# A change to a kernel

A Trainium2 kernel in Tile. Each change is traced through the code before it is run; then its result is given, and at the end why.

## The inputs

The reference program's inputs, by name, type and shape:

~~~text
x: float32 [64, 128, 256]
ctx_1024: float32 [64, 128, 256]
L0_xattn_Wq: float32 [256, 16]
L0_xattn_bq: float32 [16]
L0_xattn_Wout: float32 [256, 256]
L0_xattn_bout: float32 [256]
L0_ffn_w_gate: float32 [704, 256]
L0_ffn_w_up: float32 [704, 256]
L0_ffn_w_down: float32 [256, 704]
~~~

## The kernel

This version passes the check below. Parts that the changes do not touch are left out, as marked.

~~~python
from contextlib import ExitStack
import numpy as np
import concourse.bass as bass
import concourse.bacc as bacc
import concourse.tile as tile
from concourse import mybir
from concourse.bass_utils import run_bass_kernel_spmd
from concourse.masks import make_identity
from concourse._compat import with_exitstack
F32 = mybir.dt.float32
F16 = mybir.dt.float16
BF16 = mybir.dt.bfloat16
I32 = mybir.dt.int32
I16 = mybir.dt.int16
U16 = mybir.dt.uint16
AF = mybir.ActivationFunctionType
ALU = mybir.AluOpType
AX = mybir.AxisListType
PSUM = bass.MemoryType.PSUM
P = 128
D = 256
NF = 704
NB = NF // 16
XB = D // 16
EPS = 1e-5
TINY = 1e-12
XS = 1024.0
MAGIC_PAT = 1.5 * 2.0**29
MAGIC_TWO = 1.5 * 2.0**24
NEG = -3.0e38
GAP = {"PE": 0, "V": 127, "A": 143, "G": 100, "SP": 0}
CROSS = 200
LOOK = 120
class Ring:
    def __init__(self, pool, name, shape, dt, bufs):
        self.pool, self.name, self.shape, self.dt, self.bufs = pool, name, shape, dt, bufs
        self.made = []
    def new(self):
        b = Buf(self, len(self.made))
        self.made.append(b)
        return b
class Buf:
    def __init__(self, ring, n):
        self.ring, self.n, self.ops, self.tile = ring, n, [], None
    @property
    def t(self):
        if self.tile is None:
            r = self.ring
            self.tile = r.pool.tile(r.shape, r.dt, tag=r.name, bufs=r.bufs, name=f"{r.name}_{self.n}")
        return self.tile
class Op:
    __slots__ = ("eng", "cost", "fn", "deps", "succ", "dl", "lat", "n", "left", "end", "bufs", "after")
class Order:
    def __init__(self):
        self.ops, self.last_w, self.readers, self.free, self.rings = [], {}, {}, dict.fromkeys(GAP, 0.0), []
    def ring(self, pool, name, shape, dt, bufs=1):
        r = Ring(pool, name, shape, dt, bufs)
        self.rings.append(r)
        return r
    def op(self, eng, cost, fn, r=(), w=(), dl=1e9, lat=0, after=()):
        o = Op()
        o.eng, o.cost, o.fn, o.dl, o.lat, o.n = eng, cost, fn, dl, lat, len(self.ops)
        o.deps, o.succ, o.end, o.bufs, o.after = set(), [], None, set(), set(after)
        for k in r:
            if k in self.last_w:
                o.deps.add(self.last_w[k])
        for k in w:
            if k in self.last_w:
                o.deps.add(self.last_w[k])
            o.deps.update(self.readers.get(k, ()))
        for k in r:
            self.readers.setdefault(k, set()).add(o)
        for k in w:
            self.last_w[k] = o
            self.readers[k] = set()
        for k in (*r, *w):
            b = k[0] if isinstance(k, tuple) else k
            if isinstance(b, Buf) and b not in o.bufs:
                o.bufs.add(b)
                b.ops.append(o)
        o.deps.discard(o)
        self.ops.append(o)
        return o
    def emit(self):
        for ring in self.rings:
            for b in ring.made:
                first = b.ops[0]
                if b.n:
                    first.after.add(ring.made[b.n - 1].ops[0])
                if b.n >= ring.bufs:
                    first.deps.update(ring.made[b.n - ring.bufs].ops)
                first.deps.discard(first)
        self.rings = []
        todo = self.ops
        for o in todo:
            o.left = 0
            for d in o.deps | o.after:
                if d.end is None:
                    d.succ.append(o)
                    o.left += 1
        order, stack, left = [], [o for o in todo if not o.left], {o: o.left for o in todo}
        while stack:
            o = stack.pop()
            order.append(o)
            for s in o.succ:
                left[s] -= 1
                if not left[s]:
                    stack.append(s)
        assert len(order) == len(todo)
        for o in reversed(order):
            for s in o.succ:
                o.dl = min(o.dl, s.dl - self.gap(o, s) - s.cost)
        avail = {e: [] for e in GAP}
        for o in todo:
            if not o.left:
                avail[o.eng].append(o)
        for _ in range(len(todo)):
            best = None
            for e, lst in avail.items():
                if lst:
                    at = min(max(self.free[e], self.ready(o)) for o in lst)
                    if best is None or at < best[0]:
                        best = (at, e)
            at, e = best
            lst = avail[e]
            o = min(
                (o for o in lst if max(self.free[e], self.ready(o)) <= at + LOOK), key=lambda o: (o.dl, o.n)
            )
            lst.remove(o)
            o.end = max(self.free[e], self.ready(o)) + o.cost
            self.free[e] = o.end
            o.fn()
            for s in o.succ:
                s.left -= 1
                if not s.left:
                    avail[s.eng].append(s)
        self.ops = []
    @staticmethod
    def gap(d, o):
        return d.lat + (GAP[o.eng] if d.eng == o.eng and not d.lat else CROSS)
    def ready(self, o):
        return max((d.end + self.gap(d, o) for d in o.deps), default=0.0)
@with_exitstack
def xattn_ffn(ctx: ExitStack, tc: tile.TileContext, x, xt, cx, wq, bq, wo, bo, wgu, wd, out):
    nc = tc.nc
    PE, V, A, G, SP = nc.tensor, nc.vector, nc.scalar, nc.gpsimd, nc.sync
    const = ctx.enter_context(tc.tile_pool(name="const", bufs=1))
    res = ctx.enter_context(tc.tile_pool(name="res", bufs=1))
    S = Order()
    op = S.op
    WgH = res.tile([P, 2, 11, P], F16, name="WgH")
    WgL = res.tile([P, 2, 11, P], F16, name="WgL")
    WdH = res.tile([P, 2, 11, P], F16, name="WdH")
    WdL = res.tile([P, 2, 6, P], F16, name="WdL")
    O = [res.tile([P, D + 1], F32, name=f"O{g}") for g in range(4)]
    MT = res.tile([P, P], F32, name="MT")
    ident = const.tile([P, P], F32, name="ident")
    make_identity(nc, ident)
    ones = const.tile([P, P], F32, name="ones")
    V.memset(ones, 1.0)
    onesm = const.tile([P, P], F32, name="onesm")
    V.memset(onesm, 1.0 / D)
    sel = const.tile([P, 48], F32, name="sel")
    V.memset(sel, 0.0)
    V.memset(sel[:, 16:17], 1.0 / D)
    c_half = const.tile([P, 1], F32, name="c_half")
    V.memset(c_half, 0.5)
    c_mhalf = const.tile([P, 1], F32, name="c_mhalf")
    V.memset(c_mhalf, -0.5)
    c_eps = const.tile([P, 1], F32, name="c_eps")
    V.memset(c_eps, EPS)
    pidx = const.tile([P, 1], I32, name="pidx")
    G.iota(pidx, pattern=[[0, 1]], base=0, channel_multiplier=1)
    bits_i = const.tile([P, 7], I32, name="bits_i")
    bits = const.tile([P, 7], U16, name="bits")
# ... lines 176 to 178 left out
    gscale = const.tile([P, 1], F32, name="gscale")
    dscale = const.tile([P, 1], F32, name="dscale")
    htiny = const.tile([P, 1], F32, name="htiny")
    uh = const.tile([P, 1], F32, name="uh")
    ug = const.tile([P, 1], F32, name="ug")
    ud = const.tile([P, 1], F32, name="ud")
    warm = const.tile([P, 1], F32, name="warm")
    A.activation(warm, c_half, AF.Sqrt)
    Xi = S.ring(res, "Xi", [P, 4, D], F32, 2)
    X = [Xi.new() for _ in range(2)]
    def load_x(q):
        op("SP", 1460, lambda: SP.dma_start(X[q].t, x[:, q]), w=[(X[q], i) for i in range(4)], lat=1900)
    def skew(W, key, **kw):
        for k in range(7):
            s = 64 >> k
            n = P + s - 1
            op(
                "V",
                220,
                lambda k=k, s=s, n=n: V.copy_predicated(
                    W[:, 0:n], bits[:, k : k + 1].broadcast_to([P, n]), W[:, s : s + n]
                ),
                w=[key],
                **kw,
            )
    def snap1(c):
        V.tensor_scalar(c.bitcast(I16), c.bitcast(I16), MAGIC_PAT, MAGIC_PAT, ALU.add, ALU.subtract)
    def snap2(c):
        V.tensor_scalar(c, c, MAGIC_TWO, MAGIC_TWO, ALU.add, ALU.subtract)
    SLOT = 5450.0
    LC = 3
    MARGIN = 2
    LOADS = "x0 wq bq x1 x2 x3 x4 x5 x6 x7 wg x8 x9 x10 x11 wd c0 x12 x13 x14 x15 c1 c2 c3 c4 wo bo c5 c6 c7 X0 X1"
    TO = 66000.0
    TG = 80000.0
    TW = 62000.0
    def x_rings(pool, tag, n, bufs, many):
        def xr(name, shape, dt, nb=None):
            return S.ring(pool, f"{name}{tag}", shape, dt, min(nb or bufs, many))
        return {
            "neg": xr("neg", [P, n], F32),
            "ssq": xr("ssq", [P, n], F32),
            "cc": xr("cc", [P, n, D], F32, 3),
            "junk": xr("junk", [P, D], BF16, 1),
            "am": xr("am", [P, n, XB], F32),
            "y": xr("y", [P, n], F32),
            "t": xr("tt", [P, n], F32),
            "rz": xr("rz", [P, n, XB], F32),
            "shb": xr("shb", [P, n, XB], BF16),
            "s16": xr("s16", [P, 2, n, XB], F16),
            "z": xr("z", [P, n, D], F32),
            "k": xr("k", [P, n, D], I16),
            "c": xr("c", [P, n, D], BF16),
            "xhl": xr("xhl", [P, n, 2, D], F16),
            "xT": xr("xT", [P, n, 4, P], F16, 4),
        }
    xT_of = {}
    def x_stage(R, q, i0, nt, fast, due):
        g, hq = q % 4, q // 4
        T = {k: r.new() for k, r in R.items()}
        Xq = X[q]
        tiles = range(nt)
        sh = [P, nt, XB]
        def sub(k):
            return T[k].t[:, 0:nt]
        def add(lo, hi):
            def f():
                v = Xq.t[:, i0 + lo : i0 + hi]
                e = V if fast else G
                e.tensor_tensor(v, v, O[g][:, 0:D].unsqueeze(1).broadcast_to([P, hi - lo, D]), ALU.add)
            n = hi - lo
            op(
                "V" if fast else "G",
                (60 + 270 * n) if fast else 576 * n,
                f,
                r=[("O", g)],
                w=[(Xq, i0 + i) for i in range(lo, hi)],
            )
        op(
            "V",
            131,
            lambda: V.tensor_scalar(
                sub("neg"), MT[:, 32 * g + 4 * hq + i0 : 32 * g + 4 * hq + i0 + nt], O[g][:, D : D + 1], -1.0, ALU.add, ALU.mult
            ),
            r=[("O", g), "MT"],
            w=[T["neg"]],
        )
        step = 1 if nt == 1 else 2
        for lo in range(0, nt, step):
            add(lo, lo + step)
        for i in tiles:
            op(
                "A",
                400,
                lambda i=i: A.activation(
                    T["cc"].t[:, i], Xq.t[:, i0 + i], AF.Identity, bias=T["neg"].t[:, i : i + 1]
                ),
                r=[(Xq, i0 + i), T["neg"]],
                w=[(T["cc"], i)],
            )
        for i in tiles:
            op(
                "A",
                400,
                lambda i=i: A.activation(
                    T["junk"].t, T["cc"].t[:, i], AF.Square, accum_out=T["ssq"].t[:, i : i + 1]
                ),
                r=[(T["cc"], i)],
                w=[T["ssq"], T["junk"]],
            )
        ccs = [(T["cc"], i) for i in tiles]
        op(
            "V",
            60 + 270 * nt,
            lambda: V.tensor_reduce(
                sub("am"),
                sub("cc").rearrange("p t (j b) -> p t b j", b=XB),
                AX.X,
                ALU.max,
                apply_absolute_value=True,
            ),
            r=ccs,
            w=[T["am"]],
        )
        ssq, y, t = (lambda: sub("ssq")), (lambda: sub("y")), (lambda: sub("t"))
        if fast:
            op(
                "A",
                300,
                lambda: A.activation(t(), ssq(), AF.Sqrt, bias=c_eps, scale=1.0 / D),
                r=[T["ssq"], "tbl"],
                w=[T["t"]],
            )
            op("V", 75, lambda: V.reciprocal(y(), t()), r=[T["t"]], w=[T["y"]])
            op("V", 72, lambda: V.tensor_scalar(t(), t(), TINY / 4.0, None, ALU.mult), w=[T["t"]])
        else:
            op("V", 72, lambda: V.tensor_scalar(ssq(), ssq(), 1.0 / D, EPS, ALU.mult, ALU.add), w=[T["ssq"]])
            op(
                "V",
# ... lines 318 to 322 left out
            op(
                "V",
                72,
                lambda: V.tensor_scalar(
                    y().bitcast(I32), y().bitcast(I32), -1.0, float(0x5F3759DF), ALU.mult, ALU.add
                ),
                w=[T["y"]],
            )
            for _ in range(3):
# ... lines 332 to 338 left out
                op("V", 73, lambda: V.tensor_tensor(t(), t(), ssq(), ALU.mult), r=[T["ssq"]], w=[T["t"]])
                op(
                    "V",
                    73,
                    lambda: V.scalar_tensor_tensor(y(), t(), 1.5, y(), ALU.add, ALU.mult),
                    r=[T["t"]],
                    w=[T["y"]],
# ... lines 346 to 353 left out
        op(
            "V",
            120,
            lambda: V.scalar_tensor_tensor(
                sub("am"), sub("am"), 1.0 / 24.0, t().unsqueeze(2).broadcast_to(sh), ALU.mult, ALU.max
            ),
            r=[T["t"]],
            w=[T["am"]],
        )
        op("V", 60 + 102 * nt, lambda: V.reciprocal(sub("rz"), sub("am")), r=[T["am"]], w=[T["rz"]])
        op(
            "V",
            130,
            lambda: V.scalar_tensor_tensor(
                sub("am"), sub("am"), XS, y().unsqueeze(2).broadcast_to(sh), ALU.mult, ALU.mult
            ),
            r=[T["y"]],
            w=[T["am"]],
        )
        def s16(e):
            return T["s16"].t[:, e, 0:nt]
        op("A", 147, lambda: A.copy(sub("shb"), sub("am")), r=[T["am"]], w=[T["shb"]])
        op("A", 147, lambda: A.copy(s16(0), sub("shb")), r=[T["shb"]], w=[(T["s16"], 0)])
        op(
            "V",
            130,
            lambda: V.tensor_tensor(s16(1), sub("am"), s16(0), ALU.subtract),
            r=[T["am"], (T["s16"], 0)],
            w=[(T["s16"], 1)],
        )
        for i in tiles:
            def zf(i=i):
                (V if fast else G).tensor_tensor(
                    T["z"].t[:, i].rearrange("p (j b) -> p j b", b=XB),
                    T["cc"].t[:, i].rearrange("p (j b) -> p j b", b=XB),
                    T["rz"].t[:, i].unsqueeze(1).broadcast_to([P, 16, XB]),
                    ALU.mult,
                )
            op("V" if fast else "G", 330 if fast else 687, zf, r=[(T["cc"], i), T["rz"]], w=[(T["z"], i)])
        n = nt * D
        op(
            "A",
            190 + 0.83 * n,
            lambda: A.activation(sub("k"), sub("z"), AF.Identity, bias=c_half),
            r=[(T["z"], i) for i in tiles],
            w=[T["k"]],
        )
        op(
            "A",
            190 + 0.83 * n,
            lambda: A.activation(sub("c"), sub("k"), AF.Identity, bias=c_mhalf),
            r=[T["k"]],
            w=[T["c"]],
        )
        op("V", 70 + 0.26 * n, lambda: snap1(sub("c")), w=[T["c"]])
        op("V", 70 + 0.26 * n, lambda: snap2(sub("c")), w=[T["c"]])
        for e in range(2):
            op(
                "V",
                70 + 0.52 * n,
                lambda e=e: V.tensor_tensor(
                    T["xhl"].t[:, 0:nt, e].rearrange("p t (j b) -> p t j b", b=XB),
                    sub("c").rearrange("p t (j b) -> p t j b", b=XB),
                    s16(e).unsqueeze(2).broadcast_to([P, nt, 16, XB]),
                    ALU.mult,
                ),
                r=[T["c"], (T["s16"], e)],
                w=[(T["xhl"], e)],
            )
        op(
            "SP",
            450 * nt,
            lambda: SP.dma_start_transpose(
                sub("xT").rearrange("p t k n -> p (t k) n"), sub("xhl").rearrange("p t e n -> p (t e n)")
            ),
            r=[(T["xhl"], 0), (T["xhl"], 1)],
            w=[T["xT"]],
            lat=1900,
            dl=due - 2000,
        )
        for i in tiles:
            xT_of[4 * q + i0 + i] = (T["xT"], i)
    R1 = x_rings(res, "i", 1, 2, 2)
    ctx.enter_context(tc.manual_schedule())
    with ExitStack() as ph1:
        rp = ph1.enter_context(tc.tile_pool(name="rp", bufs=1))
        wp = ph1.enter_context(tc.tile_pool(name="wp", bufs=1))
        pp = ph1.enter_context(tc.tile_pool(name="pp", bufs=1, space=PSUM))
        Wg = wp.tile([P, 11, D], F32, name="Wg")
        Wdn = wp.tile([P, 2, NF], F32, name="Wdn")
        Wq = wp.tile([P, 2, 32], F32, name="Wq")
        Bq = wp.tile([P, 1], F32, name="Bq")
        Wo = wp.tile([P, 2, D + 1], F32, name="Wo")
        Bo = wp.tile([P, D + 1], F32, name="Bo")
        pss = pp.tile([P, 512], F32, name="pss")[:, 0:P]
        pmn = pp.tile([P, 512], F32, name="pmn")[:, 0:P]
        pg = pp.tile([P, 512], F32, name="pg")[:, 0:P]
        r_m = S.ring(pp, "pm", [P, 512], F32, 2)
        r_q = S.ring(pp, "pq", [P, 512], F32, 1)
        r_c = S.ring(pp, "pk", [P, 512], F32, 1)
        r_v = S.ring(pp, "pv", [P, 512], F32, 1)
        r_xt = S.ring(rp, "xt", [P, 2, 512], F32, 8)
        r_s = S.ring(rp, "s", [P, 512], F32, 6)
        r_sq = S.ring(rp, "xsq", [P, 2, 512], F32, 5)
# ... lines 458 to 475 left out
        prev, at = (), 0.0
        for n in LOADS.split():
            cost, w, f = loads[n]
            prev = (op("SP", cost, f, w=w, lat=1900, dl=at, after=prev),)
            at += cost
        qT = wp.tile([P, 16, 16, 8], F32, name="qT")
        kT = wp.tile([P, 16, P], F32, name="kT")
        Vn = wp.tile([P, 4, 16, 16], F32, name="Vn")
        def qv(hq):
            return qT[:, 4 * hq : 4 * hq + 4].rearrange("p h b r -> p (h b r)")
        xss, xsqs = {}, {}
        for i in range(16):
# ... lines 488 to 490 left out
            m = r_m.new()
            op("G", 1225, lambda b=b, s=s: G.tensor_tensor(s.t, b.t[:, 0], b.t[:, 1], ALU.add), r=[b], w=[s])
            op("PE", 860, lambda s=s, m=m: PE.matmul(m.t, onesm, s.t, start=True, stop=True), r=[s], w=[m])
            op(
                "V",
                1135,
                lambda b=b, m=m: V.tensor_tensor(
                    b.t, b.t, m.t.unsqueeze(1).broadcast_to([P, 2, 512]), ALU.subtract
                ),
                r=[m],
                w=[b],
            )
            op("A", 950, lambda b=b, u=u: A.activation(u.t, b.t, AF.Square), r=[b], w=[u])
            op("G", 1225, lambda u=u: G.tensor_tensor(u.t[:, 0], u.t[:, 0], u.t[:, 1], ALU.add), w=[u])
            if i % 4 == 3:
                hq = i // 4
                qs = [4 * hq + g for g in range(4)]
                def tiled(dst, lhs, src, first, last):
                    for g in range(4):
                        PE.matmul(
                            dst[32 * g : 32 * g + 32],
                            lhs,
                            src(g),
                            start=first,
                            stop=last,
                            tile_position=(0, 32 * g),
                            skip_group_check=True,
                        )
                def row(k):
                    return sel[:, 16 - k : 48 - k]
                def f_mean(hq=hq):
                    for h in range(4):
                        k = 4 * hq + h
                        tiled(pmn, row(k), lambda g: xss[4 * hq + g].t[:, h * P : (h + 1) * P], k == 0, k == 15)
                def f_q(hq=hq, pq=None):
                    for kt in range(2):
                        tiled(pq.t, Wq[:, kt], lambda g: xts[4 * hq + g].t[:, kt], kt == 0, kt == 1)
                def f_ss(hq=hq):
                    for h in range(4):
                        k = 4 * hq + h
                        tiled(pss, row(k), lambda g: xsqs[4 * hq + g].t[:, 0, h * P : (h + 1) * P], k == 0, k == 15)
# ... lines 532 to 536 left out
        rstd = wp.tile([P, P], F32, name="rstd")
        mrow = wp.tile([P, P], F32, name="mrow")
        op("A", 250, lambda: A.activation(rstd, pss, AF.Sqrt, bias=c_eps), r=["pss"], w=["rstd", "tbl"])
        op("A", 1300, lambda: A.activation(warm, c_half, AF.Exp), w=["tbl"], dl=0.0)
        op("V", 880, lambda: V.reciprocal(rstd, rstd), w=["rstd"])
        for hq in range(4):
            pR = r_m.new()
            def f_R(hq=hq, pR=pR):
                for h in range(4):
                    for g in range(4):
                        k = 32 * g + 4 * hq + h
                        PE.matmul(
                            pR.t[32 * g : 32 * g + 32, h * P : (h + 1) * P],
                            ident[:, k : k + 1].broadcast_to([P, 32]),
                            rstd,
                            start=True,
                            stop=True,
                            tile_position=(0, 32 * g),
                            skip_group_check=True,
                        )
            op("PE", 1180, f_R, r=["rstd"], w=[pR])
# ... lines 558 to 564 left out
            op(
                "A",
                640,
                lambda hq=hq: A.activation(qv(hq), qv(hq), AF.Identity, bias=Bq),
                r=["Bq"],
                w=[("qT", hq)],
# ... lines 571 to 575 left out
        sg = wp.tile([P, 11, XB], F32, name="sg")
        rg = wp.tile([P, 11, XB], F32, name="rg")
        sd = wp.tile([P, 2, NB], F32, name="sd")
        rd = wp.tile([P, 2, NB], F32, name="rd")
        st3 = wp.tile([P, 3], F32, name="st3")
        sq = wp.tile([P, 11, XB], F32, name="sq")
        rown = wp.tile([P, 11], F32, name="rown")
        dg = wp.tile([P, 3, P], F32, name="dg")
        gm = wp.tile([P, 3], F32, name="gm")
        p2 = wp.tile([P, 3], F32, name="p2")
        ip2 = wp.tile([P, 3], F32, name="ip2")
        HgN = wp.tile([P, 2, 11, P], F16, tag="HN", name="HgN")
        LgN = wp.tile([P, 2, 11, P], F16, tag="LN", name="LgN")
        gch = ((0, 4), (4, 8), (8, 11))
        def amax_op(n, dst, src, nb, r, w):
            op(
                "V",
                100 + 1.05 * n,
                lambda: V.tensor_reduce(
                    dst, src.rearrange("p r (j b) -> p r b j", b=nb), AX.X, ALU.max, apply_absolute_value=True
                ),
                r=r,
                w=w,
            )
        for n, (a0, a1) in enumerate(gch):
            amax_op((a1 - a0) * D, sg[:, a0:a1], Wg[:, a0:a1], XB, [("Wg", n)], ["sg"])
        amax_op(1408, sd, Wdn, NB, ["Wd"], ["sd"])
        op("V", 160, lambda: V.tensor_scalar(sg, sg, 1.0 / 24.0, TINY / 4.0, ALU.mult, ALU.max), w=["sg"])
        op("V", 1150, lambda: V.reciprocal(rg, sg), r=["sg"], w=["rg"])
        op("V", 110, lambda: V.tensor_scalar(sd, sd, 1.0 / 24.0, TINY / 4.0, ALU.mult, ALU.max), w=["sd"])
        op("V", 600, lambda: V.reciprocal(rd, sd), r=["sd"], w=["rd"])
        op("V", 240, lambda: V.tensor_reduce(st3[:, 0:1], sg.rearrange("p r b -> p (r b)"), AX.X, ALU.max), r=["sg"], w=["st3"])
        op("V", 150, lambda: V.tensor_reduce(st3[:, 1:2], sd.rearrange("p r b -> p (r b)"), AX.X, ALU.max), r=["sd"], w=["st3"])
        op("V", 240, lambda: V.tensor_tensor(sq, sg, sg, ALU.mult), r=["sg"], w=["sq"])
        op("V", 240, lambda: V.tensor_reduce(rown, sq, AX.X, ALU.add), r=["sq"], w=["rown"])
        op("V", 70, lambda: V.tensor_reduce(st3[:, 2:3], rown, AX.X, ALU.max), r=["rown"], w=["st3"])
        for k in range(3):
            op("V", 130, lambda k=k: V.tensor_scalar(dg[:, k], ident, st3[:, k : k + 1], None, ALU.mult), r=["st3"], w=["dg"])
        pm_w = r_v.new()
        op(
            "PE",
            860,
            lambda: PE.matmul(pm_w.t[:, 0 : 3 * P], ones, dg.rearrange("p k n -> p (k n)"), start=True, stop=True),
            r=["dg"],
            w=[pm_w],
# ... lines 621 to 628 left out
        def ts(dst, src, s1, s2, o0, o1=None):
            if o1 is None:
                return lambda: V.tensor_scalar(dst, src, s1, None, o0)
            return lambda: V.tensor_scalar(dst, src, s1, s2, o0, o1)
        op("V", 70, ts(gm[:, 2:3], gm[:, 2:3], 1024.0 * 576.0 * 16.0, None, ALU.mult), w=["gm"])
# ... lines 634 to 666 left out
            def c():
                return kb.t[:, 0:n].bitcast(BF16)
# ... lines 669 to 681 left out
        def g_view(t, a0, a1):
            return t[:, :, a0:a1, :].rearrange("p h c n -> p c h n")
        for n, (a0, a1) in enumerate(gch):
            sub = Wg[:, a0:a1]
            w4 = sub.rearrange("p c (h n) -> p c h n", n=P)
            m = (a1 - a0) * D
            quant(sub, sg[:, a0:a1], rg[:, a0:a1], XB, ("Wg", n), "sg", "rg")
            op(
                "A",
# ... lines 691 to 704 left out
        def tr(dst, src):
            return lambda: SP.dma_start_transpose(dst.rearrange("p h c n -> p (h c) n"), src())
        op("SP", 2464, tr(WgH, lambda: HgN.rearrange("p h c n -> p (h c n)")), r=["HN"], w=["WgH"], dl=TW, lat=1900)
        op("SP", 2464, tr(WgL, lambda: LgN.rearrange("p h c n -> p (h c n)")), r=["LN"], w=["WgL"], dl=TW, lat=1900)
        quant(Wdn, sd, rd, NB, "Wd", "sd", "rd")
        Hd = {}
        def d_hi():
            Hd["h"] = wp.tile([P, 2, 2 * NF], F16, tag="HN", name="HdN")
            A.copy(Hd["h"][:, :, 0:NF], Wdn)
        def d_lo():
            Hd["l"] = wp.tile([P, 2, 6 * P], F16, tag="LN", name="LdN")
            G.memset(Hd["l"][:, :, NF : 6 * P], 0.0)
            G.tensor_tensor(Hd["l"][:, :, 0:NF], Wdn, Hd["h"][:, :, 0:NF], ALU.subtract)
        op("A", 1370, d_hi, r=[("Wd", 0), ("Wd", 1)], w=["HN"])
        op("V", 435, lambda: V.tensor_copy(Hd["h"][:, :, NF : 2 * NF], Hd["h"][:, :, 0:NF]), w=["HN"])
        op("G", 2900, d_lo, r=[("Wd", 0), ("Wd", 1), "HN"], w=["LN"])
        op("SP", 2464, tr(WdH, lambda: Hd["h"].rearrange("p h n -> p (h n)")), r=["HN"], w=["WdH"], dl=TW + 8000, lat=1900)
        op("SP", 1344, tr(WdL, lambda: Hd["l"].rearrange("p h n -> p (h n)")), r=["LN"], w=["WdL"], dl=TW + 8000, lat=1900)
        for j in range(8):
            ct = cts[j]
            pk = r_c.new()
            def f_k(ct=ct, pk=pk):
                for kt in range(2):
                    for g in range(4):
                        PE.matmul(
                            pk.t[32 * g : 32 * g + 32, 0:256],
                            Wq[:, kt],
                            ct.t[:, kt, g],
                            start=(kt == 0),
                            stop=(kt == 1),
                            tile_position=(0, 32 * g),
                            skip_group_check=True,
                        )
            op("PE", 900, f_k, r=[ct, "Wq"], w=[pk])
            op(
                "A",
                360,
                lambda j=j, pk=pk: A.activation(
                    kT[:, 2 * j : 2 * j + 2].rearrange("p b t -> p (b t)"), pk.t[:, 0:256], AF.Identity, bias=Bq
                ),
                r=[pk, "Bq"],
                w=[("kT", j)],
            )
            def f_g(j=j):
                for b in (2 * j, 2 * j + 1):
                    PE.matmul(pg, kT[:, b], qT[:, :, b, :], start=(b == 0), stop=(b == 15))
            last_g = op("PE", 430, f_g, r=[("kT", j)] + [("qT", h) for h in range(4)], w=["pg"])
        for j in range(8):
            pv = r_v.new()
            def f_v(j=j, pv=pv):
                for b in range(2):
                    PE.transpose(pv.t[:, b * P : (b + 1) * P], kT[:, 2 * j + b], ident)
            op("PE", 430, f_v, r=[("kT", j)], w=[pv], after=(last_g,))
            op(
                "A",
# ... lines 760 to 767 left out
        W = wp.tile([P, 2 * P], F32, name="Wcor")
        C2 = wp.tile([P, P], F32, name="C2")
        C3 = wp.tile([P, P], F32, name="C3")
        ma = wp.tile([P, 8], F32, name="ma")
        mb = wp.tile([P, 8], F32, name="mb")
        mc = wp.tile([P, 8], F32, name="mc")
        V.memset(mc, NEG)
        nbias = wp.tile([P, 1], F32, name="nbias")
        E = wp.tile([P, P], F32, name="E")
        es = wp.tile([P, 1], F32, name="es")
        M = wp.tile([P, 2 * P], F32, name="M")
        Wp = wp.tile([P, 2, D + 1], F32, name="Wp")
        op(
            "V",
            331,
            lambda: V.tensor_copy(
                W.rearrange("p (a s) -> p a s", a=2), pg.unsqueeze(1).broadcast_to([P, 2, P])
            ),
            r=["pg"],
# ... lines 787 to 789 left out
        pc = r_v.new()
        op("PE", 430, lambda: PE.matmul(pc.t[:, 0:P], ones, W[:, 0:P], start=True, stop=True), r=["W"], w=[pc])
        C = lambda: pc.t[:, 0:P]
        op("V", 202, lambda: V.max(ma, C()), r=[pc], w=["ma"])
# ... lines 794 to 801 left out
        op(
            "A",
            293,
            lambda: A.activation(E, C(), AF.Exp, bias=nbias, scale=1.0 / 1024.0),
            r=[pc, "nbias", "tbl"],
            w=["E"],
        )
        op("A", 1300, lambda: A.activation(warm, c_half, AF.Sqrt), w=["tbl"], dl=TO)
        op("V", 202, lambda: V.max(mb, C2), r=["C2"], w=["mb"])
        op("V", 71, lambda: V.tensor_copy(mc[:, 0:4], mb[:, 0:4]), r=["mb"], w=["mc"])
        op("V", 202, lambda: V.match_replace(C3, mc, C2, NEG), r=["mc", "C2"], w=["C3"])
        op(
            "V",
            335,
            lambda: V.scalar_tensor_tensor(
                M.rearrange("p (a s) -> p a s", a=2),
                C3.unsqueeze(1).broadcast_to([P, 2, P]),
                NEG,
                E.unsqueeze(1).broadcast_to([P, 2, P]),
                ALU.is_equal,
                ALU.mult,
# ... lines 823 to 828 left out
        op("V", 69, lambda: V.tensor_scalar(es, es, 0.5, None, ALU.mult), w=["es"])
        op("V", 75, lambda: V.reciprocal(es, es), w=["es"])
        wm = wp.tile([P, 3], F32, name="wm")
        op("V", 600, lambda: V.tensor_reduce(wm[:, 0:2], Wo[:, :, 0:D], AX.X, ALU.add), r=["Wo"], w=["wm"])
        op("V", 330, lambda: V.tensor_reduce(wm[:, 2:3], Bo[:, 0:D], AX.X, ALU.add), r=["Bo"], w=["wm"])
        op("V", 70, lambda: V.tensor_scalar(Wo[:, :, D], wm[:, 0:2], 1.0 / D, None, ALU.mult), r=["wm"], w=["Wo"])
        op(
# ... lines 836 to 841 left out
        for k in range(2):
            pr = r_m.new()
            op(
                "PE",
                860,
                lambda k=k, pr=pr: PE.matmul(pr.t[:, 0 : D + 1], M[:, 0:P], Wo[:, k], start=True, stop=True),
                r=["M", "Wo"],
                w=[pr],
            )
            if k == 0:
                f = lambda pr=pr: A.activation(Wp[:, 0], pr.t[:, 0 : D + 1], AF.Copy, scale=es)
            else:
                f = lambda pr=pr: V.tensor_scalar(Wp[:, 1], pr.t[:, 0 : D + 1], es, None, ALU.mult)
            op("AV"[k], 390, f, r=[pr, "es"], w=[("Wp", k)])
        for g in range(4):
            po = (r_m, r_q, r_m, r_c)[g].new()
            Vg = Vn[:, g].rearrange("p b (r e) -> p e (b r)", e=2)
            for e in range(2):
                op(
                    "PE",
                    860,
                    lambda g=g, e=e, po=po, Vg=Vg: PE.matmul(
                        po.t[:, 0 : D + 1], Vg[:, e], Wp[:, e], start=(e == 0), stop=(e == 1)
                    ),
                    r=["Vn", ("Wp", e)],
                    w=[po],
                )
            op(
                "V",
                336,
                lambda g=g, po=po: V.tensor_tensor(O[g], po.t[:, 0 : D + 1], Bo, ALU.add),
                r=[po, "Bo"],
                w=[("O", g)],
                dl=TG if g < 2 else TG + SLOT,
            )
        x_stage(R1, 0, 0, 1, True, TG)
        x_stage(R1, 0, 1, 1, True, TG + SLOT)
        op("A", 1300, lambda: A.activation(warm, c_half, AF.Silu), w=["tbl"], dl=TG)
        S.emit()
    xs = ctx.enter_context(tc.tile_pool(name="xs", bufs=1))
    hs = ctx.enter_context(tc.tile_pool(name="hs", bufs=1))
    pp2 = ctx.enter_context(tc.tile_pool(name="pp2", bufs=1, space=PSUM))
    T0 = xT_of[0][0].ops[-1].end + 2000.0
    WgHf = WgH.rearrange("p h c n -> p h (c n)")
    WgLf = WgL.rearrange("p h c n -> p h (c n)")
    NG = 2 * NF
    chunks = ((0, 512), (512, 1024), (1024, NG))
    def hr(name, shape, dt, bufs=2):
        return S.ring(hs, name, shape, dt, bufs)
    Q = {
        "g": hr("g", [P, NF], F32),
        "h": hr("h", [P, NF], F32),
        "s": hr("hs", [P, NB], F32),
        "r": hr("hr", [P, NB], F32),
        "hz": hr("hz", [P, NF], F32),
        "sb": hr("hsb", [P, NB], BF16),
        "s16": hr("hs16", [P, 2, NB], F16),
        "k": hr("hk", [P, NF], I16),
        "c": hr("hc", [P, NF], BF16),
        "hl": hr("hl", [P, 2, NF], F16),
        "hT": hr("hT", [P, 11, P], F16, 4),
        "ev": hr("ev", [P, D], F32),
        "pg": S.ring(pp2, "gu", [P, 1536], F32, 2),
        "pd": S.ring(pp2, "pd", [P, 512], F32, 2),
    }
    def hv(t):
        return t.rearrange("p (j b) -> p j b", b=NB)
    def tile_ops(t):
        B = {k: r.new() for k, r in Q.items()}
        xT, xi = xT_of[t]
        t0 = T0 + SLOT * t
        for n, (c0, c1) in enumerate(chunks):
            def f(c0=c0, c1=c1):
                src = xT.t[:, xi]
                ops = [(0, WgHf, 0), (1, WgHf, 1), (0, WgLf, 0), (1, WgLf, 1), (2, WgHf, 0), (3, WgHf, 1)]
                for m, (b, w, k) in enumerate(ops):
                    PE.matmul(B["pg"].t[:, c0:c1], src[:, b], w[:, k, c0:c1], start=(m == 0), stop=(m == 5))
            op("PE", 6 * (c1 - c0) * 0.422, f, r=[xT, "WgH", "WgL"], w=[(B["pg"], n)], dl=t0 + 1200 * n)
        op(
            "A",
            731,
            lambda: A.activation(B["g"].t, B["pg"].t[:, 0:NF], AF.Silu, scale=ug),
            r=[(B["pg"], 0), (B["pg"], 1), "tbl"],
            w=[B["g"]],
        )
        op(
            "V",
            863,
            lambda: V.scalar_tensor_tensor(B["h"].t, B["pg"].t[:, NF:NG], uh, B["g"].t, ALU.mult, ALU.mult),
            r=[(B["pg"], 1), (B["pg"], 2), B["g"]],
            w=[B["h"]],
        )
        op(
            "V",
            802,
            lambda: V.tensor_reduce(
                B["s"].t,
                B["h"].t.rearrange("p (j b) -> p b j", b=NB),
                AX.X,
                ALU.max,
                apply_absolute_value=True,
            ),
            r=[B["h"]],
            w=[B["s"]],
        )
        op("V", 152, lambda: V.tensor_scalar(B["s"].t, B["s"].t, 1.0 / 24.0, htiny, ALU.mult, ALU.max), w=[B["s"]])
        op("V", 344, lambda: V.reciprocal(B["r"].t, B["s"].t), r=[B["s"]], w=[B["r"]])
        op(
            "G",
            1629,
            lambda: G.tensor_tensor(
                hv(B["hz"].t), hv(B["h"].t), B["r"].t.unsqueeze(1).broadcast_to([P, 16, NB]), ALU.mult
            ),
            r=[B["h"], B["r"]],
            w=[B["hz"]],
        )
        op("A", 130, lambda: A.copy(B["sb"].t, B["s"].t), r=[B["s"]], w=[B["sb"]])
        op("A", 130, lambda: A.copy(B["s16"].t[:, 0], B["sb"].t), r=[B["sb"]], w=[(B["s16"], 0)])
        op(
            "V",
            115,
            lambda: V.tensor_tensor(B["s16"].t[:, 1], B["s"].t, B["s16"].t[:, 0], ALU.subtract),
            r=[B["s"], (B["s16"], 0)],
            w=[(B["s16"], 1)],
        )
        op("A", 773, lambda: A.activation(B["k"].t, B["hz"].t, AF.Identity, bias=c_half), r=[B["hz"]], w=[B["k"]])
        op("A", 773, lambda: A.activation(B["c"].t, B["k"].t, AF.Identity, bias=c_mhalf), r=[B["k"]], w=[B["c"]])
        op("V", 252, lambda: snap1(B["c"].t), w=[B["c"]])
        op("V", 252, lambda: snap2(B["c"].t), w=[B["c"]])
        op(
            "V",
            802,
            lambda: V.tensor_tensor(
                B["hl"].t.rearrange("p e (j b) -> p e j b", b=NB),
                hv(B["c"].t).unsqueeze(1).broadcast_to([P, 2, 16, NB]),
                B["s16"].t.unsqueeze(2).broadcast_to([P, 2, 16, NB]),
                ALU.mult,
            ),
            r=[B["c"], (B["s16"], 0), (B["s16"], 1)],
            w=[B["hl"]],
        )
        op(
            "SP",
            1232,
            lambda: SP.dma_start_transpose(B["hT"].t, B["hl"].t.rearrange("p e n -> p (e n)")),
            r=[B["hl"]],
            w=[B["hT"]],
            lat=1900,
        )
        def f_d():
            hT = B["hT"].t
            pd = B["pd"].t[:, 0:D]
            for b in range(11):
                PE.matmul(pd, hT[:, b], WdH[:, :, b], start=(b == 0), stop=False)
            for b in range(5):
                PE.matmul(pd, hT[:, b], WdL[:, :, b], start=False, stop=False)
            PE.matmul(pd, hT[0:64, 5], WdL[0:64, :, 5], start=False, stop=True)
        op("PE", 1853, f_d, r=[B["hT"], "WdH", "WdL"], w=[B["pd"]], dl=t0 + SLOT * LC)
        op(
            "A",
            358,
            lambda: A.activation(B["ev"].t, B["pd"].t[:, 0:D], AF.Copy, scale=ud),
            r=[B["pd"]],
            w=[B["ev"]],
        )
        q, i = divmod(t, 4)
        v = lambda: X[q].t[:, i]
        op("G", 576, lambda: G.tensor_tensor(v(), v(), B["ev"].t, ALU.add), r=[B["ev"]], w=[(X[q], i)])
        op("SP", 370, lambda: SP.dma_start(out[:, q, i], v()), r=[(X[q], i)], dl=t0 + SLOT * (LC + 2), lat=1900)
    Xr = S.ring(xs, "X", [P, 4, D], F32, 6)
    X += [Xr.new() for _ in range(14)]
    R4 = x_rings(xs, "", 4, 2, 9)
    x_stage(R4, 0, 2, 2, False, T0 + 2 * SLOT)
    for q in range(1, 16):
        if q > 1:
            load_x(q)
        x_stage(R4, q, 0, 4, False, T0 + SLOT * (4 * q - MARGIN))
    for t in range(64):
        tile_ops(t)
    S.emit()
_PERM_D = np.arange(D).reshape(XB, 16).T.reshape(-1)
_PERM_F = np.arange(NF).reshape(NB, 16).T.reshape(-1)
def kernel(
    x,
    ctx_1024,
    L0_xattn_Wq,
    L0_xattn_bq,
    L0_xattn_Wout,
    L0_xattn_bout,
    L0_ffn_w_gate,
    L0_ffn_w_up,
    L0_ffn_w_down,
):
    f = lambda a: np.asarray(a)
    x, cx, wq, bq = f(x), f(ctx_1024), f(L0_xattn_Wq), f(L0_xattn_bq)
    wo, bo = f(L0_xattn_Wout), f(L0_xattn_bout)
    wg, wu, wd = f(L0_ffn_w_gate), f(L0_ffn_w_up), f(L0_ffn_w_down)
    c = np.ascontiguousarray
    x_l = c(
        x.reshape(4, 16, 4, 4, 8, XB, 16).transpose(1, 4, 2, 0, 3, 6, 5).reshape(P, 16, 4, D)
    )
    xt_l = c(
# ... lines 1044 to 1046 left out
    def padq(w):
        z = np.zeros((P, 2, 32), w.dtype)
        z[:, :, :16] = w.reshape(2, P, 16).transpose(1, 0, 2)
        return z
    wq_l = padq(wq)
    bq_l = np.zeros((4, 32), bq.dtype)
# ... lines 1053 to 1058 left out
    wgu_l = c(wgu.reshape(11, P, D).transpose(1, 0, 2))
    wd_l = c(wd[_PERM_D][:, _PERM_F].reshape(2, P, NF).transpose(1, 0, 2))
    arrs = {
        "x": x_l,
# ... lines 1063 to 1070 left out
    }
    nc = bacc.Bacc("TRN2", target_bir_lowering=False, num_devices=1)
    aps = {
        k: nc.dram_tensor(f"in_{k}_dram", v.shape, mybir.dt.from_np(v.dtype), kind="ExternalInput").ap()
        for k, v in arrs.items()
    }
    y = nc.dram_tensor("out_0_dram", (P, 16, 4, D), F32, kind="ExternalOutput").ap()
# ... lines 1078 to 1080 left out
    o = r.results[0]["out_0_dram"]
    o = o.reshape(16, 8, 4, 4, 4, 16, XB).transpose(3, 0, 2, 4, 1, 6, 5).reshape(64, 128, D)
    return c(o)
~~~

## The check

Each version is built for the chip and then run in the instruction-level simulator with its race detector on. The run must end, and the outputs must be finite and agree with the reference within bounds. A version can fail by a data race, a semaphore race, a deadlock, NaN or inf, wrong values, a read of memory that it has not written, or a refusal by the build. The simulator fills memory that was never written with NaN and refuses most reads of bytes that still belong to an earlier tile. Tile gives a tile its slot at its first write; tiles of one tag take their slots in the order in which the code first writes them, while other ready work may be reordered; a deadlock over slots is found when the kernel is built.

## Change 1, to the kernel above

~~~diff
--- before.py
+++ after.py
@@ -85,6 +85,8 @@
         for ring in self.rings:
             for b in ring.made:
                 first = b.ops[0]
+                for o in b.ops[1:]:
+                    o.after.add(first)
                 if b.n:
                     first.after.add(ring.made[b.n - 1].ops[0])
                 if b.n >= ring.bufs:
@@ -226,14 +228,12 @@
             "rz": xr("rz", [P, n, XB], F32),
             "shb": xr("shb", [P, n, XB], BF16),
             "s16": xr("s16", [P, 2, n, XB], F16),
-            "z": xr("z", [P, n, D], F32),
             "k": xr("k", [P, n, D], I16),
-            "c": xr("c", [P, n, D], BF16),
             "xhl": xr("xhl", [P, n, 2, D], F16),
             "xT": xr("xT", [P, n, 4, P], F16, 4),
         }
     xT_of = {}
-    def x_stage(R, q, i0, nt, fast, due):
+    def x_stage(R, q, i0, nt, fast, due, alu):
         g, hq = q % 4, q // 4
         T = {k: r.new() for k, r in R.items()}
         Xq = X[q]
@@ -241,15 +241,16 @@
         sh = [P, nt, XB]
         def sub(k):
             return T[k].t[:, 0:nt]
+        def cv():
+            return sub("k").bitcast(BF16)
         def add(lo, hi):
             def f():
                 v = Xq.t[:, i0 + lo : i0 + hi]
-                e = V if fast else G
-                e.tensor_tensor(v, v, O[g][:, 0:D].unsqueeze(1).broadcast_to([P, hi - lo, D]), ALU.add)
+                (V if alu == "V" else G).tensor_tensor(v, v, O[g][:, 0:D].unsqueeze(1).broadcast_to([P, hi - lo, D]), ALU.add)
             n = hi - lo
             op(
-                "V" if fast else "G",
-                (60 + 270 * n) if fast else 576 * n,
+                alu,
+                (60 + 270 * n) if alu == "V" else 650 * n if n == 1 else 613 * n,
                 f,
                 r=[("O", g)],
                 w=[(Xq, i0 + i) for i in range(lo, hi)],
@@ -383,41 +384,40 @@
         )
         for i in tiles:
             def zf(i=i):
-                (V if fast else G).tensor_tensor(
-                    T["z"].t[:, i].rearrange("p (j b) -> p j b", b=XB),
+                (V if alu == "V" else G).tensor_tensor(
+                    T["cc"].t[:, i].rearrange("p (j b) -> p j b", b=XB),
                     T["cc"].t[:, i].rearrange("p (j b) -> p j b", b=XB),
                     T["rz"].t[:, i].unsqueeze(1).broadcast_to([P, 16, XB]),
                     ALU.mult,
                 )
-            op("V" if fast else "G", 330 if fast else 687, zf, r=[(T["cc"], i), T["rz"]], w=[(T["z"], i)])
+            op(alu, 330 if alu == "V" else 687, zf, r=[T["rz"]], w=[(T["cc"], i)])
         n = nt * D
         op(
             "A",
             190 + 0.83 * n,
-            lambda: A.activation(sub("k"), sub("z"), AF.Identity, bias=c_half),
-            r=[(T["z"], i) for i in tiles],
+            lambda: A.activation(sub("k"), sub("cc"), AF.Identity, bias=c_half),
+            r=ccs,
             w=[T["k"]],
         )
         op(
             "A",
             190 + 0.83 * n,
-            lambda: A.activation(sub("c"), sub("k"), AF.Identity, bias=c_mhalf),
-            r=[T["k"]],
-            w=[T["c"]],
-        )
-        op("V", 70 + 0.26 * n, lambda: snap1(sub("c")), w=[T["c"]])
-        op("V", 70 + 0.26 * n, lambda: snap2(sub("c")), w=[T["c"]])
+            lambda: A.activation(cv(), sub("k"), AF.Identity, bias=c_mhalf),
+            w=[T["k"]],
+        )
+        op("V", 70 + 0.26 * n, lambda: snap1(cv()), w=[T["k"]])
+        op("V", 70 + 0.26 * n, lambda: snap2(cv()), w=[T["k"]])
         for e in range(2):
             op(
                 "V",
                 70 + 0.52 * n,
                 lambda e=e: V.tensor_tensor(
                     T["xhl"].t[:, 0:nt, e].rearrange("p t (j b) -> p t j b", b=XB),
-                    sub("c").rearrange("p t (j b) -> p t j b", b=XB),
+                    cv().rearrange("p t (j b) -> p t j b", b=XB),
                     s16(e).unsqueeze(2).broadcast_to([P, nt, 16, XB]),
                     ALU.mult,
                 ),
-                r=[T["c"], (T["s16"], e)],
+                r=[T["k"], (T["s16"], e)],
                 w=[(T["xhl"], e)],
             )
         op(
@@ -433,7 +433,7 @@
         )
         for i in tiles:
             xT_of[4 * q + i0 + i] = (T["xT"], i)
-    R1 = x_rings(res, "i", 1, 2, 2)
+    R1 = x_rings(res, "i", 1, 4, 4)
     ctx.enter_context(tc.manual_schedule())
     with ExitStack() as ph1:
         rp = ph1.enter_context(tc.tile_pool(name="rp", bufs=1))
@@ -874,8 +874,8 @@
                 w=[("O", g)],
                 dl=TG if g < 2 else TG + SLOT,
             )
-        x_stage(R1, 0, 0, 1, True, TG)
-        x_stage(R1, 0, 1, 1, True, TG + SLOT)
+        for i in range(4):
+            x_stage(R1, 0, i, 1, True, TG + i * SLOT, "VVGG"[i])
         op("A", 1300, lambda: A.activation(warm, c_half, AF.Silu), w=["tbl"], dl=TG)
         S.emit()
     xs = ctx.enter_context(tc.tile_pool(name="xs", bufs=1))
@@ -890,10 +890,9 @@
         return S.ring(hs, name, shape, dt, bufs)
     Q = {
         "g": hr("g", [P, NF], F32),
-        "h": hr("h", [P, NF], F32),
+        "h": hr("h", [P, NF], F32, 3),
         "s": hr("hs", [P, NB], F32),
         "r": hr("hr", [P, NB], F32),
-        "hz": hr("hz", [P, NF], F32),
         "sb": hr("hsb", [P, NB], BF16),
         "s16": hr("hs16", [P, 2, NB], F16),
         "k": hr("hk", [P, NF], I16),
@@ -950,10 +949,10 @@
             "G",
             1629,
             lambda: G.tensor_tensor(
-                hv(B["hz"].t), hv(B["h"].t), B["r"].t.unsqueeze(1).broadcast_to([P, 16, NB]), ALU.mult
+                hv(B["h"].t), hv(B["h"].t), B["r"].t.unsqueeze(1).broadcast_to([P, 16, NB]), ALU.mult
             ),
-            r=[B["h"], B["r"]],
-            w=[B["hz"]],
+            r=[B["r"]],
+            w=[B["h"]],
         )
         op("A", 130, lambda: A.copy(B["sb"].t, B["s"].t), r=[B["s"]], w=[B["sb"]])
         op("A", 130, lambda: A.copy(B["s16"].t[:, 0], B["sb"].t), r=[B["sb"]], w=[(B["s16"], 0)])
@@ -964,7 +963,7 @@
             r=[B["s"], (B["s16"], 0)],
             w=[(B["s16"], 1)],
         )
-        op("A", 773, lambda: A.activation(B["k"].t, B["hz"].t, AF.Identity, bias=c_half), r=[B["hz"]], w=[B["k"]])
+        op("A", 773, lambda: A.activation(B["k"].t, B["h"].t, AF.Identity, bias=c_half), r=[B["h"]], w=[B["k"]])
         op("A", 773, lambda: A.activation(B["c"].t, B["k"].t, AF.Identity, bias=c_mhalf), r=[B["k"]], w=[B["c"]])
         op("V", 252, lambda: snap1(B["c"].t), w=[B["c"]])
         op("V", 252, lambda: snap2(B["c"].t), w=[B["c"]])
@@ -1011,11 +1010,10 @@
     Xr = S.ring(xs, "X", [P, 4, D], F32, 6)
     X += [Xr.new() for _ in range(14)]
     R4 = x_rings(xs, "", 4, 2, 9)
-    x_stage(R4, 0, 2, 2, False, T0 + 2 * SLOT)
     for q in range(1, 16):
         if q > 1:
             load_x(q)
-        x_stage(R4, q, 0, 4, False, T0 + SLOT * (4 * q - MARGIN))
+        x_stage(R4, q, 0, 4, False, T0 + SLOT * (4 * q - MARGIN), "G")
     for t in range(64):
         tile_ops(t)
     S.emit()
~~~

### Trace

1. Hunks in order.
- `emit`: every later op of a Buf gets an `after` edge to `b.ops[0]`. This affects emission order only.
- `x_rings`: rings `z` (F32) and `c` (BF16) are removed. `x_stage` gains `alu`.
- `cv()` is a BF16 view of `k`. `add` picks its engine by `alu`.
- `zf` scales `cc` in place. `k` is made from `cc`. `c` is written over `k`. Both snaps and `xhl` read `cv()`.
- `R1` goes from `(1, 2, 2)` to `(1, 4, 4)`, in pool `res`.
- Phase 1 runs `x_stage` for i = 0..3 of q = 0, all with `fast=True`, alu V, V, G, G.
- `Q`: `h` gets 3 slots and `hz` is removed. The G multiply is in place on `h`, and `k` reads `h`.
- `x_stage(R4, 0, 2, 2, ...)` is removed. The other calls pass `"G"`.

2. Can the new `after` edges close a cycle? All `deps` drawn in `op` point to earlier-created ops, and `b.ops[0]` is the earliest op of its Buf. The ring edges point from a Buf's first op to ops of earlier Bufs. Each stage or tile creates its ops after the previous stage's. For `X`, `load_x(q)` with q ≥ 8 depends on the ops of `X[q-6]`, including those in `tile_ops`, which need only `xT` of that earlier q. `xT` has 4 slots, so stage q waits on stage q-4's tiles, with no edge back. Ops already emitted have `d.end` set and are skipped. The assertion `len(order) == len(todo)` holds.

3. In-place `zf` on `cc`. Its `w=[(T["cc"], i)]` collects the Identity writer and both readers, the Square (`r=[(T["cc"], i)]`) and the `tensor_reduce` (`r=ccs`). So it is emitted after them. It also needs `rz`, which follows the reduce. The `k` activation has `r=ccs`, whose last writers are the `zf` ops. Tile adds semaphores from the emitted order. Input and output patterns are identical, so element n is read before it is overwritten. No later op wants the unscaled `cc`, since `xhl` uses `cv()` and `s16`.

4. `c` over `k`. I16 and BF16 are both 2 bytes, so `cv()` has shape [P, nt, 256] on the same bytes. `A.activation(cv(), sub("k"), ...)` reads an int16 and writes a bf16 at the same address. `w=[T["k"]]` chains k-write, convert, `snap1`, `snap2`. The `xhl` ops read `T["k"]` after `snap2`. `snap1` does `c.bitcast(I16)` on the view and gets the `k` bytes back, the same bf16 patterns it saw in the old `c`. The operand is SBUF and 2-byte aligned. The next occupant of the slot depends on all ops of this Buf, including the `xhl` reads.

5. In-place multiply on `h`. Writer: the `scalar_tensor_tensor`. The one earlier reader is the `tensor_reduce` into `s`, picked up by `w=[B["h"]]`. The `k` activation reads `B["h"]` after G. Slots: t = 0, 1, 2 are fresh, t = 3 waits on t = 0's ops, and t = 63 waits on t = 60's. G reads only SBUF here, and each partition reads its own row.

6. Four fast stages with R1. Slots are `min(nb or bufs, many)`: 4 for most rings, `cc` 3, `junk` 1, `xT` 4.
- `xT`: all four tiles stay live into phase 2 for `tile_ops` 0..3. Four Bufs and four slots, so none waits.
- `cc`: stage 3 reuses stage 0's slot. `first.deps` holds stage 0's `cc` ops, the last being the `k` activation, which needs nothing from stage 3.
- Indices: g = 0, hq = 0, so `MT[:, i0:i0+1]` for i0 = 0..3. `X[0].t[:, i0]` has i0 < 4. `xT_of` gets keys 0..3 with xi = 0, inside [P, 1, 4, P]. Stage q = 1 gives 4..7 and q = 15 gives 60..63, so all 64 are covered.
- The G ops in stages 2 and 3 touch `Xq`, `O[0]`, `cc` and `rz`, all SBUF. `("O", 0)` and `"MT"` are read keys, as are the `Xq` keys on the write side, so the X0 load comes first. The writer of `MT` and the `loads` table are left out.

7. R4 without its first stage. Ring index n now maps to q = n+1. `xT` with 4 slots: q = 5 waits on q = 1's tiles 4..7, and q = 15 on q = 11's. The removed call took only its own ring waits with it. The writes to `X[0]` rows 2 and 3 moved to phase 1, and `last_w` still carries them to `tile_ops`.

8. Activation table. Do the later Sqrt ops run under the Silu set? The Silu warm op has `w=["tbl"]`, so it is emitted after all four Sqrt readers of `"tbl"`. It is merely delayed. The Trainium skill, "ScalarE: Activation LUTs", says the compiler places a table load before any activation that needs one. Tiles 2 and 3 now use Sqrt and reciprocal in place of the Newton branch, the same formula that produces tiles 0 and 1. The same page warns that sqrt has a loose error budget and measures at most 58 ULP on [1,2), which is far below bf16 resolution. `t` is then scaled by `TINY / 4.0` in this branch.

9. SBUF, phase 1, which is the only place that grows. R1 per partition per slot: `cc` 1024, `k` 512, `xhl` 1024, `xT` 1024, `junk` 512, eight small rings about 330 bytes before padding, and the old `z` 1024 and `c` 512.
- Old: 2 × (1024 + 1024 + 512 + 512 + 1024 + 1024) + 512 + 660 = 11412.
- New: 3072 + 4 × (512 + 1024 + 1024) + 512 + 1320 = 15144.
- Growth is about 3.7 KiB in `res`.
- Printed phase-1 items in KiB: Wg/Wd f16 tiles 19.5, `O` 4, `Xi` 8, R1 15, `xt` 32, `s` 12, `xsq` 20, `Wg` 11, `Wdn` 5.5, `qT`/`kT` 16, `Vn` 4, HN/LN 11, small tiles about 16. That is about 174 KiB against roughly 208.
- The `cts` ring and the `quant` buffers are left out, so the total cannot be formed. The printed part leaves about 34 KiB.

10. SBUF, phase 2. `xs` loses `z` (2 × 4096) and `c` (2 × 2048), 12288 bytes. `hs` gains 2816 for `h` and loses 5632 for `hz`. The net is negative even with the growth of `res`. PSUM rings are unchanged: 6 + 2 = 8 banks.

11. Four transposes in phase 1 now sit beside the weight transposes. All are issued from SP, which is one descriptor stream. Tile orders each `xT` write before its matmul readers.

12. Weighing. No printed line gives a race, an unwritten read or a cycle. The riskiest new access is the in-place int16-to-bf16 conversion on `k`, closed by equal element size and the chain of `w=[T["k"]]` keys. The possible faults are, first, phase-1 SBUF space with 3.7 KiB more against an unformed total, and second, a slot deadlock from the changed order, which the ring `deps` close. The forecast is that the version passes.

Verdict before the run: it passes the check (chance of passing: 77 in 100).

### Result

The version passed the check.

## Why change 1 passed

A near version deadlocked:

~~~text
DeadlockException: Deadlock detected!
Tile cc_5_1537 (needed by I-1538, InstActivation from kernel.py::272) is waiting for a slot of tag 'cc' of pool 'xs' (bufs=3); all of that tag's slots are held by cc_2_1273, cc_3_1378, cc_4_1473.
Tile gu_8_1644 (needed by I-1645, InstMatmult from kernel.py::915) is waiting for a slot of tag 'gu' of pool 'pp2' (bufs=2); all of that tag's slots are held by gu_6_1542, gu_7_1597.
If the tiles on a line above must be live at the same time, raise bufs= for their tag or give some of them another tag.
  line 1074, in kernel: with tile.TileContext(nc) as tc:
~~~

From that version to this one:

~~~diff
--- before.py
+++ after.py
@@ -86,4 +86,6 @@
             for b in ring.made:
                 first = b.ops[0]
+                for o in b.ops[1:]:
+                    o.after.add(first)
                 if b.n:
                     first.after.add(ring.made[b.n - 1].ops[0])
~~~

The weak place was slot reuse of `cc` in pool `xs`. `emit` puts the ring wait only on `first = b.ops[0]`. `cc` is written under keys `(T["cc"], i)`, so the Identity writes for i = 1..3 carry no slot wait and could be emitted before i = 0. The deciding rule is the checker's: Tile gives a slot at the first write. `tc.manual_schedule()` makes ScalarE issue its instructions in the order in which the code emits them, so one that waits for a slot holds up everything behind it.

With `zf` in place, the last reader of `cc` is `A.activation(sub("k"), sub("cc"), ...)`, also on ScalarE. Without `o.after.add(first)`, I-1538 asks for `cc_5_1537` while `cc_2_1273`, `cc_3_1378` and `cc_4_1473` hold all three slots. Likely the `k` activation that frees `cc_2` sits behind it; the message does not name it. The `gu_8_1644` wait likely follows, since the Silu reading `gu_6_1542` queues behind I-1538.

The added lines hold every op of a Buf until `first` is emitted, and `first` follows all ops of the Buf three back. The original kernel had the same gap. There the last ScalarE use of `cc` was the Square, so likely only timing protected it.

On a chip. No chip run of this version is shown, and a pass in the simulator leaves that open.

The trace in hindsight. The pass was reached without seeing which line carries it. Step 2 tested the new `after` edges only for cycles, and step 6 checked `cc` reuse only for R1, where nt = 1 leaves one Identity write. Steps 3 to 5 closed the data hazards of the in-place edits correctly, but step 3 did not see that `zf` in place moves the last reader of `cc` onto ScalarE.

Step 12 is false: "which the ring `deps` close". They bind only `first`; the near version had them and deadlocked.

Step 9 is false: "eight small rings about 330 bytes". Before padding they sum to 240, so R1 without padding is 11232 before and 14784 after, a growth of 3552 bytes.

Steps 6 and 9 rested on left-out lines (`MT` writer, `loads`, `cts`, `quant`). The result settles that phase 1 fits in SBUF and that no slot deadlock occurs.

To carry over. When an in-place edit moves a ring tile's last reader onto the engine that first writes the ring's next tile, check that every op able to write that tile first, including writes under sub-keys, is emitted after the old tile's last reader.
